# A change to a kernel

A Trainium2 kernel in raw Bass. Each change is traced through the code before it is run; then its result is given, and at the end why.

## The inputs

From the reference program:

~~~python
kernel_name = 'mk_gnn_ffn_d2_gnn_r16_1f936d'
~~~

The reference program's inputs, by name, type and shape:

~~~text
x: float32 [625, 512]
src: int32 [20000]
dst: int32 [20000]
L0_gnn_W_conv: float32 [512, 128]
L0_gnn_b_conv: float32 [128]
L0_gnn_W_lin: float32 [128, 512]
L0_gnn_b_lin: float32 [512]
L0_ffn_Wa: float32 [3, 160, 160]
L0_ffn_ba: float32 [3, 160]
L0_ffn_Ws: float32 [3, 160, 160]
L0_ffn_bs: float32 [3, 160]
L1_gnn_W: float32 [3, 512, 512]
L1_gnn_b: float32 [3, 512]
L1_ffn_Wr: float32 [15, 512]
L1_ffn_br: float32 [15]
L1_ffn_W1: float32 [16, 512, 2048]
L1_ffn_b1: float32 [16, 2048]
L1_ffn_W2: float32 [16, 2048, 512]
L1_ffn_b2: float32 [16, 512]
~~~

## The kernel

This version passes the check below. Parts that the changes do not touch are left out, as marked.

~~~python
from contextlib import ExitStack
import numpy as np
import concourse.bass as bass
from concourse import mybir
F32 = mybir.dt.float32
BF16 = mybir.dt.bfloat16
F16 = mybir.dt.float16
I32 = mybir.dt.int32
U32 = mybir.dt.uint32
ALU = mybir.AluOpType
ACT = mybir.ActivationFunctionType
AX = mybir.AxisListType
N_NODES, DIM, N_EDGES = 625, 512, 20000
NCH = 5
NC = N_NODES // NCH
KD = DIM // 128
HALF = (N_NODES + 1) // 2
NPAD = 2 * HALF
HALVES = ((0, HALF), (HALF, N_NODES))
EPS = 1e-5
RING = 4
GROUP = RING * NC
EG = N_EDGES // GROUP
# ... lines 24 to 28 left out
GM, GT = 128, GE - 128
CASES = 4
# ... lines 31 to 33 left out
NE, HID = 16, 2048
MH = HID // 128
SA, SB_ = 64, 32
ROWS = SA + SB_
FIXED = 2
MORE = (N_NODES - 1) // SA
# ... lines 40 to 46 stand in the diff
        ctx.enter_context(nc.allow_non_contiguous_dma(reason="small bias columns"))
        def sb(name, shape, dt=F32):
            return ctx.enter_context(nc.sbuf_tensor(name, shape, dt))
        def sem(name):
            return ctx.enter_context(nc.semaphore(name))
        w1_sb = [sb(f"w1_{b}", [128, KD, HID]) for b in range(2)]
        w2_sb = [sb(f"w2_{b}", [128, MH, DIM]) for b in range(2)]
        xs = sb("xs", [128, NCH, DIM])
        xn = sb("xn", [128, NCH, DIM])
        XT = sb("XT", [128, 4 * NPAD])
        H = sb("H", [128, NCH * DIM])
        FB = sb("FB", [128, 4 * NPAD])
        C = sb("C", [128, NCH, NPAD])
        G = sb("G", [128, KD * DIM])
        ident = sb("ident", [128, 128])
# ... lines 62 to 67 left out
        iota = sb("iota", [128, NPAD], F16)
# ... lines 69 to 81 left out
        small = sb("small", [128, 760])
        ranges = sb("ranges", [1, 3, NCH], I32)
        npairs_t = sb("npairs_t", [1, 1], I32)
        home = small[:, 728:744]
        thr = small[:, 640:656]
# ... lines 87 to 92 stand in the diff
        assert RING * (SW + DW) // 2 <= 1512
        loops = G[:, 0:NCH * NC].bitcast(BF16)
        ident16 = loops[0:NC, GROUP:GROUP + NC]
        wconv = H[:, 1880:1880 + DIM].rearrange("p (k n) -> p k n", k=KD)
# ... lines 97 to 122 left out
        fold = FB[:, DIM:DIM + 16]
        lgT = FB[:, 640:640 + N_NODES]
        wr_nat = XT[0:15, 1280:1280 + DIM]
        h_sb = H[:, 0:3 * DIM].rearrange("p (t n) -> p t n", t=3)
        xT = [H[:, 1536 + b * KD * SA:1536 + (b + 1) * KD * SA].rearrange("p (k s) -> p k s", k=KD) for b in range(2)]
# ... lines 128 to 145 stand in the diff
            names = " ".join(f"d{i}" for i in range(len(dims)))
            if len(dims) > 1:
                v = v.rearrange(f"p ({names}) -> p {names}", **{f"d{i}": d for i, d in enumerate(dims)})
            return v
        leaf = sv(150, NCH, NE)
        keys = sv(716, NCH)
        oh16 = small[:, 230:230 + NCH * NE // 2].bitcast(BF16).rearrange("p (c e) -> p c e", e=NE)
        s_edges, s_x, s_wconv, s_blin, s_cols = (sem(n) for n in ("edges_in", "x_in", "wconv_in", "blin_in", "cols_in"))
        s_wlin, s_ffnw, s_win, s_gw, s_bg2 = (sem(n) for n in ("wlin_in", "ffnw_in", "win_in", "gnnw_in", "bg2_in"))
        s_w1 = [sem(f"w1_in{b}") for b in range(2)]
        s_w2 = [[sem(f"w2_in{b}_{q}") for q in range(4)] for b in range(2)]
        s_iota, s_ident, s_rev, s_ones, s_loops, s_winz = (sem(n) for n in
            ("iota_ready", "ident_ready", "rev_ready", "ones_ready", "loops_ready", "win_cleared"))
        s_pool = sem("pool_chain")
        s_wz = sem("ffn_weights_cleared")
        s_dve = sem("dve_chain")
        s_var, s_std, s_ln = sem("var_ready"), sem("std_ready"), sem("layernorm_ready")
        s_tp, s_tpc = sem("transposed"), sem("transposed_copied")
        s_h0, s_h0c = sem("h0_ready"), sem("h0_copied")
        s_onehot, s_used = sem("onehot_ready"), sem("onehot_used")
        s_er, s_mm, s_ecol, s_mmrow, s_range = (sem(n) for n in ("edge_floats", "group_min_max", "edge_columns", "min_max_rows", "ranges_ready"))
        s_near, s_dhot, s_go = sem("square_distances"), sem("target_onehot_ready"), sem("group_start")
        s_blk, s_h0s = sem("block_counted"), sem("h0_scaled")
        s_sq, s_disc, s_ct, s_turned, s_A = (sem(n) for n in
            ("sqrt_degree_ready", "inverse_ready", "block_scaled", "block_turned", "adjacency_ready"))
        s_agg0, s_agg0c, s_lin, s_x1 = sem("agg0_ready"), sem("agg0_copied"), sem("lin_ready"), sem("x1_ready")
# ... lines 172 to 178 stand in the diff
        s_lg, s_oh, s_rank, s_table = (sem(n) for n in ("logits", "onehot16", "ranks", "table_ready"))
# ... lines 180 to 193 stand in the diff
        def rows16(n):
            return ((0, n // 16 * 16), (n // 16 * 16, n))
        n_ffnw = [0]
        @block.sync
        def _(sp):
            for i, e in enumerate((src, dst)):
                sp.dma_start(ei[:, i, :], e.rearrange("(g e) -> g e", e=GROUP)).then_inc(s_edges, 16)
            xv = x.rearrange("(c p) d -> p c d", p=NC)
            for a, b in rows16(NC):
                sp.dma_start(xs[a:b, :, :], xv[a:b]).then_inc(s_x, 16)
            sp.dma_start(wconv, Wconv.rearrange("(k p) n -> p k n", p=128)).then_inc(s_wconv, 16)
            sp.wait_ge(s_wz, 1)
            sp.dma_start(bconv_c[:, :], bconv.rearrange("(p a) -> p a", a=1)).then_inc(s_cols, 16)
            for l in range(2):
                sp.dma_start(bg_c[:, l, :], bg[l, :].rearrange("(k p) -> p k", p=128)).then_inc(s_cols, 16)
            sp.dma_start(br_b[0:NC, :], br.rearrange("(a n) -> a n", a=1).to_broadcast([NC, 15])).then_inc(s_cols, 16)
# ... lines 210 to 228 left out
            sp.wait_ge(s_winz, 1)
            for q, (w, b) in enumerate(((Wa, ba), (Ws, bs))):
                for s in range(2):
                    for f0, i0 in ((0, 0), (2, 35)):
                        for f in range(2):
                            r = 2 * (f0 + f) + s
                            sp.dma_start(win[r:r + 1, 2 * q + s, :], w[0, :, i0 + f:i0 + f + 1].rearrange("o a -> a o")).then_inc(s_win, 16)
                    sp.dma_start(win[8 + s:9 + s, 2 * q + s, :], b[0:1, :]).then_inc(s_win, 16)
            for b in range(2):
                for k in range(KD):
                    sp.dma_start(w1_sb[b][:, k, :], W1[b, k * 128:(k + 1) * 128, :]).then_inc(s_w1[b], 16)
                for q in range(4):
                    sp.dma_start(w2_sb[b][:, 4 * q:4 * q + 4, :],
                                 W2[b, q * DIM:(q + 1) * DIM, :].rearrange("(p m) n -> p m n", p=128)).then_inc(s_w2[b][q], 16)
            sp.wait_ge(s_blk, NCH)
            sp.dma_start(blin_b[0:NC, :], blin.rearrange("(a n) -> a n", a=1).to_broadcast([NC, DIM])).then_inc(s_blin, 16)
            sp.wait_ge(s_h0, 2)
            sp.dma_start(wlin, Wlin).then_inc(s_wlin, 16)
            sp.wait_ge(s_y3, 3)
            for l in range(3):
                if l:
                    sp.wait_ge(s_gh, NCH * l)
                sp.dma_start(Gw, Wg[l].rearrange("(k p) n -> p k n", p=128)).then_inc(s_gw, 16)
                if l == 0:
# ... lines 253 to 259 stand in the diff
                for b in range(2):
                    done = 2 * p + b + 1
                    e = sp.value_load(tab[0:1, bass.ds(done + 1, 1)], min_val=0, max_val=NE - 1)
                    for k in range(KD):
                        if k < KD - 1:
                            sp.wait_ge(s_w1u, (done - 1) * (KD - 1) + k + 1)
                        else:
                            sp.wait_ge(s_h, done * 2)
                        sp.dma_start(w1_sb[b][:, k, :], W1[bass.ds(e, 1), k * 128:(k + 1) * 128, :].rearrange("a p n -> (a p) n")).then_inc(s_w1[b], 16)
                    for q in range(4):
# ... lines 270 to 280 stand in the diff
            def link(ins):
                n[0] += 1
                ins.then_inc(s_pool, 1)
                pool.wait_ge(s_pool, n[0])
            nc.gpsimd.iota(iota_i[:, :], pattern=[[1, NPAD]], base=0, channel_multiplier=0).then_inc(s_iota, 1)
            nc.gpsimd.iota(part_i, pattern=[[0, 1]], base=0, channel_multiplier=1)
            nc.gpsimd.iota(rev_i, pattern=[[0, NCH * 4], [-1, 16]], base=16, channel_multiplier=0).then_inc(s_rev, 1)
# ... lines 288 to 297 left out
            nc.gpsimd.memset(S[:, :, NPAD:SW], 1.0).then_inc(s_ones, 1)
            link(nc.gpsimd.memset(loops[:, :], 0.0))
            nc.gpsimd.affine_select(out=ident16, in_=ident16, compare_op=ALU.not_equal, fill=1.0, base=0,
                                    pattern=[[-1, NC]], channel_multiplier=1).then_inc(s_loops, 1)
            nc.gpsimd.memset(G[:, 1024:1024 + 4 * GE], 0.0).then_inc(s_winz, 1)
            pool.wait_ge(s_blk, NCH)
# ... lines 304 to 309 stand in the diff
            def sqrt_var(batches=ALL_CHUNKS):
                for first, end in batches:
                    batch_no[0] += 1
                    act.wait_ge(s_var, batch_no[0])
                    nc.scalar.activation(rstd[0:NC, first:end], rstd[0:NC, first:end], ACT.Sqrt).then_inc(s_std, 1)
            tp_no = [0]
            def copy_chunk(c, bank):
                tp_no[0] += 1
                act.wait_ge(s_tp, tp_no[0])
                nc.scalar.activation(XTn[:, :, c * NC:(c + 1) * NC], P[:, bank, 0:KD * NC].rearrange("p (k n) -> p k n", k=KD),
                                     ACT.Copy).then_inc(s_tpc, 1)
# ... lines 321 to 326 left out
            def target_onehots(t):
# ... lines 328 to 331 left out
                with act.Fori(0, length) as u:
                    act.wait_ge(s_dhot, (base + u) * ACT_D + ACT_D)
                    act.sem_inc(s_go, 1)
# ... lines 335 to 402 left out
            nc.scalar.activation(lgT[:, 0:4 * NC], P[:, 7, 0:4 * NC], ACT.Copy).then_inc(s_lgc, 1)
            copy_chunk(4, 6)
            nc.scalar.activation(rstd[0:1, 0:1], ones[0:1, 0:1], ACT.Gelu)
            act.sem_inc(s_ycp, 1)
            act.wait_ge(s_table, 1)
            last = act.value_load(npairs_t[0:1, 0:1], min_val=NE // 2 - 1, max_val=MAX_PAIRS - 1)
            def tile_out(p, b, end=False):
                i = 2 * p + b
                more = end and b == 0
                act.wait_ge(s_bTc, i + 1)
# ... lines 413 to 419 left out
                if more:
                    act.wait_ge(s_hTB, 1)
                    for m in range(MH):
                        c = 4 * (m % 4) + m // 4
# ... lines 424 to 435 stand in the diff
            for b in range(2):
                tile_out(last, b, end=True)
        @block.tensor
        def _(pe):
# ... lines 440 to 444 left out
            for i in range(2):
                for j in range(RING):
                    at = (i * RING + j) * EG
# ... lines 448 to 450 left out
            for i in range(2):
                mm = nc.tensor.matmul(P[0:1, 7, i * EG:(i + 1) * EG], stats[0:EG, 0, i:i + 1], ident[0:EG, 0:EG], start=True, stop=True)
            mm.then_inc(s_mmrow, 1)
# ... lines 454 to 488 left out
            def conv_chunk(c, bank, at):
                pe.wait_ge(s_tpc, c + 1)
                for k in range(KD):
                    mm = nc.tensor.matmul(P[0:NC, bank, at:at + 128], XTn[:, k, c * NC:(c + 1) * NC],
# ... lines 493 to 498 left out
            for k in range(5):
                bank, at = (6, k * 128) if k < 4 else (7, 128)
# ... lines 501 to 529 left out
            for c in range(NCH):
                for i, (a, b) in enumerate(HALVES):
                    mm = nc.tensor.matmul(P[:, 2 + i, 0:b - a], h0[0:NC, c, :], C[0:NC, c, a:b], start=(c == 0), stop=(c == NCH - 1))
# ... lines 533 to 548 left out
            for g in range(4 * NT):
# ... lines 550 to 557 left out
                if layer == 0:
                    w = win[:, t, 0:GM] if t < CASES else win_tail.rearrange("p c n -> p (c n)")
                    mm = nc.tensor.matmul(bank, w, fT[:, a:b], start=True, stop=True)
                elif t < CASES:
                    tail = slice(t * GT, (t + 1) * GT)
                    nc.tensor.matmul(bank, wmid[:, t // 2, :], ffn_features(0, t)[:, a:b], start=True, stop=False)
                    mm = nc.tensor.matmul(bank, wmid[tail, 2, :], ffn_features(0, CASES)[tail, a:b], start=False, stop=True)
                else:
                    nc.tensor.matmul(bank, wmid[:, 4, :], ffn_features(0, CASES)[:, a:b], start=True, stop=False, skip_group_check=True)
                    for c in range(CASES):
                        mm = nc.tensor.matmul(P[c * GT:(c + 1) * GT, g % 8, 0:b - a], wmid[:, 3, c * GT:(c + 1) * GT],
                                              ffn_features(0, c)[:, a:b], start=False, stop=True, skip_group_check=True)
                mm.then_inc(s_fm, 1)
            for h, (a, b) in enumerate(HALVES):
# ... lines 572 to 574 left out
                for t in range(NT):
                    mm = nc.tensor.matmul(P[0:2 * CASES, 4 + h, 0:b - a], w3_T[:, t, :], ffn_features(1, t)[:, a:b],
# ... lines 577 to 586 left out
            def gnn_h(l, first=False):
                pe.wait_ge(s_gw, 16 * (l + 1))
                for c in range(NCH):
                    if first:
                        pe.wait_ge(s_tpc, NCH + c + 1)
                    for k in range(KD):
                        if not first and c == 0 and k in (0, KD - 1):
                            pe.wait_ge(s_gac, l * (2 * KD) - (2 if k == 0 else 0))
                        mm = nc.tensor.matmul(P[0:NC, c, :], XTn[:, k, c * NC:(c + 1) * NC], Gw[:, k, :], start=(k == 0), stop=(k == KD - 1))
                    mm.then_inc(s_gh, 1)
            gnn_h(0, first=True)
            with pe.Fori(0, 2) as l:
                for g in range(2 * KD):
                    m, (a, b) = g // 2, HALVES[g % 2]
                    for c in range(NCH):
                        if g == 0:
                            pe.wait_ge(s_ghc, l * NCH + c + 1)
                        mm = nc.tensor.matmul(P[:, (5 + g) % 8, 0:b - a], Hn[0:NC, c, m * 128:(m + 1) * 128], C[0:NC, c, a:b],
# ... lines 605 to 607 left out
            for t in range(NCH):
                for c in range(NCH):
                    if t == 0:
                        pe.wait_ge(s_ghc, 2 * NCH + c + 1)
                    mm = nc.tensor.matmul(P[0:NC, (5 + t) % 8, :], C[0:NC, c, t * NC:(t + 1) * NC], Hn[0:NC, c, :],
                                          start=(c == 0), stop=(c == NCH - 1))
                mm.then_inc(s_ga, 1)
            def logits(bank, a, b):
                for k in range(KD):
                    mm = nc.tensor.matmul(P[32 * k:32 * (k + 1), bank, 0:b - a], wr_T[:, k, :], XTn[:, k, a:b], start=True, stop=True)
# ... lines 618 to 620 left out
            for c in range(4):
                pe.wait_ge(s_ln, 3 * NCH + c + 1)
# ... lines 623 to 625 left out
            pe.wait_ge(s_ln, 4 * NCH)
# ... lines 627 to 639 left out
            for j in range(NCH):
                mm = nc.tensor.matmul(P[:, 6, (j + 1) * NE:(NCH + 1) * NE], ones16[0:NC, :],
                                      oh16[0:NC, j:j + 1, :].to_broadcast([NC, NCH - j, NE]), start=False, stop=(j == NCH - 1), skip_group_check=True)
            mm.then_inc(s_rank, 1)
            pe.wait_ge(s_b1, 16)
# ... lines 645 to 684 stand in the diff
                w1b = w1_sb[b][:, :, :].rearrange("p k (q n) -> p k q n", q=4)
                def first_a(h, k):
                    for g in range(2):
                        mm = nc.tensor.matmul(P[g * SA:(g + 1) * SA, h, :], xT[b][:, k, :], w1a[:, k, h, g],
                                              start=(k == 0), stop=(k == KD - 1))
                    if k == KD - 1:
                        mm.then_inc(s_h, 1)
                    elif h == 1:
                        mm.then_inc(s_w1u, 1)
                def first_b(k):
                    for g in range(4):
                        mm = nc.tensor.matmul(P[g * SB_:(g + 1) * SB_, 2, :], xTB[:, k, :], w1b[:, k, g],
                                              start=(k == 0), stop=(k == KD - 1))
                    if k == KD - 1:
                        mm.then_inc(s_hB, 1)
                def turn(to, h):
                    for j in range(4):
                        t = nc.tensor.transpose(P[:, to, j * 128:(j + 1) * 128], h_sb[:, h, j * 128:(j + 1) * 128], ident[:, :])
                    return t
                for k in range(KD):
# ... lines 705 to 711 stand in the diff
                        first_b(k)
# ... lines 713 to 732 stand in the diff
                            mm = nc.tensor.matmul(P[g * SA:(g + 1) * SA, 7, 0:256], hT[:, m, :], w2_sb[b][:, m, g * 256:(g + 1) * 256],
# ... lines 734 to 763 stand in the diff
                    mm.then_inc(s_l2B, 1)
# ... lines 765 to 785 stand in the diff
            def link(ins):
                n[0] += 1
                ins.then_inc(s_dve, 1)
                dve.wait_ge(s_dve, n[0])
            tt, ts, stt = nc.vector.tensor_tensor, nc.vector.tensor_scalar, nc.vector.scalar_tensor_tensor
            dve.wait_ge(s_edges, 32)
            link(nc.vector.tensor_copy(er, ei))
            dve.sem_inc(s_er, 1)
            nc.vector.tensor_reduce(stats[0:EG, 0, 0:1], er[:, 1, :], AX.X, ALU.min)
            nc.vector.tensor_reduce(stats[0:EG, 0, 1:2], er[:, 1, :], AX.X, ALU.max).then_inc(s_mm, 1)
# ... lines 796 to 804 left out
            first = iota[0:1, 0:NCH * NC].rearrange("p (t n) -> p t n", n=NC)[:, :, 0:1].to_broadcast([1, NCH, EG])
# ... lines 806 to 821 left out
            link(ts(cnt, cnt, 1.0, None, ALU.max))
            dve.wait_ge(s_ones, 3)
            link(nc.vector.tensor_tensor_scan(cum5, ones[0:1, 0:NCH], cnt, 0.0, ALU.mult, ALU.add))
            nc.vector.tensor_copy(ranges[0:1, 0, :], lo)
# ... lines 826 to 835 stand in the diff
                lo_g = dve.value_load(ranges[0:1, 0, t:t + 1], min_val=0, max_val=EG - 1)
                length = dve.value_load(ranges[0:1, 1, t:t + 1], min_val=1, max_val=EG)
                base = dve.value_load(ranges[0:1, 2, t:t + 1], min_val=0, max_val=NCH * EG)
                even = t * NC - t % 2
                with dve.Fori(0, length) as u:
# ... lines 841 to 850 left out
            def norm(chunk_ready=None, batches=ALL_CHUNKS):
                for first, end in batches:
                    for c in range(first, end):
                        if chunk_ready:
                            chunk_ready(c)
                        last = nc.vector.bn_stats(stats[0:NC, c, :], xs[0:NC, c, :])
                    link(last)
                    for c in range(first, end):
                        last = nc.vector.bn_aggr(mv[0:NC, c, :], stats[0:NC, c, :])
# ... lines 860 to 881 left out
            for c in range(NCH):
                last = tt(xs[0:NC, c, :], xs[0:NC, c, :], blin_b[0:NC, :], ALU.add)
# ... lines 884 to 919 left out
            ts(y3T[:, 0:HALF], P[0:2 * CASES, 4, 0:HALF], b3_c[:, 0:1], None, ALU.add).then_inc(s_y3c, 1)
# ... lines 921 to 935 left out
            tt(xs[0:NC, :, 128:160], xs[0:NC, :, 128:160], oh[0:NC].rearrange("p (c s) n -> p c (s n)", s=2), ALU.add)
            link(tt(xs[0:NC, :, 160:161], xs[0:NC, :, 160:161], car[0:NC, :].unsqueeze(2), ALU.add))
            norm()
            with dve.Fori(0, 3) as l:
                for c in range(NCH):
# ... lines 941 to 946 stand in the diff
                link(tt(xn[0:NC, c, :], P[0:NC, (5 + c) % 8, :], bg2_b[0:NC, :], ALU.add))
                stt(xs[0:NC, c, :], xn[0:NC, c, :], 0.0, xs[0:NC, c, :], ALU.max, ALU.add).then_inc(s_x3, 1)
                dve.wait_ge(s_x3, c + 1)
            norm(x3_chunk, LAST_CHUNKS)
            dve.wait_ge(s_lgT, 2)
            nc.vector.tensor_copy(lgT[:, 4 * NC:N_NODES], P[:, 0, 0:NC]).then_inc(s_lgc, 1)
# ... lines 953 to 959 left out
            for d in range(4):
# ... lines 961 to 963 left out
                if d == 0:
                    nc.vector.tensor_copy(right[:, :, :, 1], here)
                    link(ts(right[:, :, :, 0], here, -1.0, 1.0, ALU.mult, ALU.add))
                else:
# ... lines 968 to 973 stand in the diff
            cmpo = sv(518, TAB + 2 - NE, NE)
            more, last2, tmp = small[:, 744:750], small[:, 750:751], small[:, 752:756]
            ts(thr[:, :], iota[:, 0:16], float(SA), None, ALU.mult)
            dve.wait_ge(s_rank, 1)
# ... lines 978 to 998 left out
            tt(sel[0:NC], iota[0:NC, 0:SA].unsqueeze(1).to_broadcast([NC, NCH, SA]),
               le[0:NC, :].unsqueeze(2).to_broadcast([NC, NCH, SA]), ALU.is_equal).then_inc(s_sel, 1)
# ... lines 1001 to 1005 left out
            nc.vector.tensor_copy(eid[:, 0:NE], iota[:, 0:NE])
            link(nc.vector.tensor_reduce(tmp[:, 0:1], top[:, :], AX.X, ALU.add))
            link(tt(cmpo[:], cnt16[:, :].unsqueeze(1).to_broadcast([128, TAB + 2 - NE, NE]),
                    iota[:, 0:TAB + 2 - NE].unsqueeze(2).to_broadcast([128, TAB + 2 - NE, NE]), ALU.is_le))
# ... lines 1010 to 1016 stand in the diff
            link(nc.vector.tensor_reduce(tmp[:, 1:2], row, AX.X, ALU.add))
            link(tt(one, one, at2, ALU.subtract))
            tt(tmp[:, 2:3], tmp[:, 1:2], tmp[:, 0:1], ALU.subtract)
            link(tt(tmp[:, 3:4], last2, tmp[:, 0:1], ALU.subtract))
            link(stt(pos, one, tmp[:, 3:4], iota[:, 0:TAB + 2], ALU.mult, ALU.add))
            link(stt(eidf, one, tmp[:, 2:3], eid, ALU.mult, ALU.add))
            nc.vector.tensor_copy(tab[0:1, :], eidf[0:1, :]).then_inc(s_table, 1)
            link(ts(row, pos, float(NE), float(SB_), ALU.min, ALU.mult))
# ... lines 1025 to 1053 stand in the diff
                for t in range(2):
# ... lines 1055 to 1092 stand in the diff
def kernel(**inputs):
    import numpy as _np
    import concourse.bacc as _bacc
    from concourse import mybir as _mybir
# ... lines 1097 to 1107 left out
~~~

## The check

Each version is built for the chip and then run in the instruction-level simulator with its race detector on. The run must end, and the outputs must be finite and agree with the reference within bounds. A version can fail by a data race, a semaphore race, a deadlock, NaN or inf, wrong values, a read of memory that it has not written, or a refusal by the build. The simulator fills memory that was never written with NaN and refuses most reads of bytes that still belong to an earlier tile. The race detector takes semaphore waits and drains, with what follows from them, as order. Queue order serves between TensorE's matmuls and transposes, except in the row-tile case below; on another engine it does not order a compute instruction's write after an earlier compute instruction's read, whatever the distance. It also counts as data races, when nothing orders them, two engines on one PSUM bank and 32-partition quadrant, reads included; two matmuls from different row tiles of one tiling mode into one bank and quadrant; and two Pool instructions in which different Q7 cores both read or both write the same 16 partitions, the cores being counted from each operand's start partition. A wait on an engine's compute instruction covers its earlier compute instructions. Most reads of SBUF or PSUM bytes last written under another tensor's name are refused, padding included.

## Change 1, to the kernel above

~~~diff
--- before.py
+++ after.py
@@ -40,7 +40,7 @@
 MAX_PAIRS = NE // 2 + -(-MORE // 2)
 TAB = 2 * MAX_PAIRS
 ROUND = 12582912.0
-FREE_BANKS = ((0, 1), (2, 5), (3, 4), (6, 7))
+EMPTY = 8192.0
 def build(nc, x, src, dst, Wconv, bconv, Wlin, blin, Wa, ba, Ws, bs, Wg, bg, Wr, br, W1, b1, W2, b2, out):
     ctx = ExitStack()
     with ctx:
@@ -87,6 +87,7 @@
         tab = small[0:1, 684:684 + TAB + 2].bitcast(I32)
         offs = small[:, 518:518 + (TAB + 2) * NCH].rearrange("p (t c) -> p t c", c=NCH)
         P = ctx.enter_context(nc.psum_tensor("P", [128, 8, 512], F32))
+        x_dram = nc.dram_tensor("normed_rows", [N_NODES, DIM], F32, kind="Internal").ap()
         sqd = H[:, 1512:1512 + ACT_D * DW // 2].bitcast(BF16).rearrange("p (r n) -> p r n", r=ACT_D)
         S = H[:, 0:RING * SW // 2].bitcast(BF16).rearrange("p (r n) -> p r n", r=RING)
         D = H[:, RING * SW // 2:RING * (SW + DW) // 2].bitcast(BF16).rearrange("p (r n) -> p r n", r=RING)
@@ -128,18 +129,27 @@
         xTB = H[:, 2048:2048 + KD * SB_].rearrange("p (k s) -> p k s", k=KD)
         hT = FB[:, 0:MH * SA].rearrange("p (m s) -> p m s", m=MH)
         hTB = FB[:, MH * SA:MH * ROWS].rearrange("p (m s) -> p m s", m=MH)
-        y_sb = XT[:, 1024:1280]
-        y_sbB = XT[:, 1280:1280 + DIM]
+        y_sb = [XT[:, 1024 + b * 256:1280 + b * 256] for b in range(2)]
+        y_sbB = XT[:, 384:512]
         sel = XT[:, 1792:1792 + NCH * SA].rearrange("p (c s) -> p c s", c=NCH)
-        selB = XT[:, 0:NCH * SB_].rearrange("p (c s) -> p c s", c=NCH)
+        x_row = XT[:, 0:256]
+        x_rowB = XT[:, 256:384]
+        in_tile = C[:, :, :].rearrange("p c n -> p (c n)")[:, 0:(TAB + 2) * NCH].rearrange("p (t c) -> p t c", c=NCH)
+        tok_tile = C[:, :, :].rearrange("p c n -> p (c n)")[:, 160:160 + (TAB + 2) * NCH].rearrange("p (t c) -> p t c", c=NCH)
+        slots = C[:, :, :].rearrange("p c n -> p (c n)")[:, 320:320 + NCH * SA].rearrange("p (c s) -> p c s", c=NCH)
+        slotsB = C[:, :, :].rearrange("p c n -> p (c n)")[:, 640:640 + NCH * SB_].rearrange("p (c s) -> p c s", c=NCH)
+        rows_f = C[:, :, :].rearrange("p c n -> p (c n)")[:, 800:800 + 2 * (TAB + 2)].rearrange("p (a t) -> p a t", a=2)
+        rows_i = C[:, :, :].rearrange("p c n -> p (c n)")[:, 860:860 + 2 * (TAB + 2)].bitcast(I32).rearrange("p (a t) -> p a t", a=2)
+        row_in, row_out = (C[:, :, :].rearrange("p c n -> p (c n)")[:, 920 + i:921 + i].bitcast(I32) for i in range(2))
+        row_inB, row_outB = (C[:, :, :].rearrange("p c n -> p (c n)")[:, 922 + i:923 + i].bitcast(I32) for i in range(2))
+        spos = C[:, :, :].rearrange("p c n -> p (c n)")[:, 930:930 + NCH]
         b1_nat = G[0:4 * NE, 0:DIM]
-        b1T = G[:, 512:768]
-        bT = [G[:, 768 + b * MH:768 + (b + 1) * MH] for b in range(2)]
-        b2_sb = G[0:NE, 1024:1024 + DIM]
-        bsel = G[0:NE, 1536:1536 + SA]
-        maps = C[:, :, :].rearrange("p c n -> p (c n)")
-        key_row, slot_of, slot_ofB = (maps[:, i * NPAD:i * NPAD + N_NODES] for i in range(3))
-        part, part64, part32, part_t = (small[:, 756 + i:757 + i] for i in range(4))
+        b1T = G[:, 512:512 + NE * (MH + 1)].rearrange("p (e m) -> p e m", e=NE)
+        b1T_flat = G[:, 512:512 + NE * (MH + 1)]
+        bT = [G[:, 800 + b * (MH + 1):800 + (b + 1) * (MH + 1)] for b in range(2)]
+        b2_rows = G[:, 1024:1024 + DIM]
+        part, half_of, quarter_of, part_t = (small[:, 756 + i:757 + i] for i in range(4))
+        token = small[:, 721:721 + NCH]
         def sv(at, *dims):
             n = int(np.prod(dims))
             v = small[:, at:at + n]
@@ -172,7 +182,7 @@
         s_feat, s_fT, s_fTc, s_wmid, s_wmidc = (sem(n) for n in ("feat_ready", "featT", "featT_copied", "wmid_T", "wmid_copied"))
         s_fm, s_fd, s_fa, s_y3 = sem("ffn_mm"), sem("ffn_dve_copied"), sem("ffn_act_copied"), sem("ffn_out_ready")
         s_fTz = sem("inputs_cleared")
-        s_sel, s_selB = sem("tile_selector_ready"), sem("more_selector_ready")
+        s_sel = sem("tile0_selector_ready")
         s_y3c, s_wint = sem("ffn_out_copied"), sem("win_tail_copied")
         s_xsum = sem("x1_plus_norm")
         s_gh, s_ghc, s_ga, s_gac, s_x3 = (sem(n) for n in ("gnn_h", "gnn_h_copied", "gnn_agg", "gnn_agg_copied", "x3_ready"))
@@ -180,14 +190,17 @@
         s_wrz, s_fold, s_lgT, s_lgc = (sem(n) for n in ("router_cleared", "fold_ready", "logits_by_feature", "logits_copied"))
         s_b2, s_b1, s_b1T, s_b1Tc = (sem(n) for n in
             ("b2_in", "b1_in", "b1_transposed", "b1_copied"))
-        s_krow, s_slot, s_bsel, s_comb, s_add = (sem(n) for n in
-            ("key_rows", "slot_map_ready", "bias_selector_ready", "rows_combined", "rows_added"))
+        s_b2z, s_xst, s_ost, s_slots, s_rows, s_idx = (sem(n) for n in
+            ("b2_cleared", "normed_stored", "x3_stored", "slots_ready", "slot_rows", "row_numbers"))
+        s_xr, s_xrB, s_rowB = sem("tile_rows_in"), sem("more_rows_in"), sem("more_cleared")
+        s_yst, s_ystB = [sem(f"tile_out_stored{b}") for b in range(2)], sem("more_out_stored")
+        s_ycpB, s_rin = sem("more_out_copied"), sem("row_numbers_picked")
+        s_xrow, s_xrowc = sem("tile0_rows"), sem("tile0_rows_copied")
         s_xT, s_xTc = sem("tile_transposed"), sem("tile_copied")
         s_h, s_hc, s_hT, s_gelu, s_l2 = (sem(n) for n in ("hidden_bank", "hidden_copied", "hidden_transposed", "gelu_done", "expert_out"))
         s_bTc, s_ycp, s_w1u = sem("tile_bias_copied"), sem("y_copied"), sem("w1_rows_used")
         s_xTB, s_xTBc, s_hB, s_hBc, s_hTB, s_geluB, s_l2B = (sem(n) for n in ("more_transposed",
             "more_copied", "more_hidden", "more_hidden_copied", "more_hidden_transposed", "more_gelu", "more_out"))
-        s_fin, s_out = sem("final_ready"), sem("out_stored")
         block = ctx.enter_context(nc.Block())
         ALL_CHUNKS = ((0, NCH),)
         LAST_CHUNKS = ((0, 3), (3, 4), (4, 5))
@@ -253,7 +266,15 @@
                     sp.dma_start(bg2_b[0:NC, :], bg[2:3, :].to_broadcast([NC, DIM])).then_inc(s_bg2, 16)
             sp.wait_ge(s_gh, NCH * 3)
             sp.dma_start(b1_nat, b1.rearrange("e (q n) -> (e q) n", q=4)).then_inc(s_b1, 16)
-            sp.dma_start(b2_sb, b2).then_inc(s_b2, 16)
+            sp.wait_ge(s_b2z, 1)
+            sp.dma_start(b2_rows[0:NE, :], b2).then_inc(s_b2, 16)
+            for c in range(NCH):
+                sp.wait_ge(s_x3, c + 1)
+                for a, b in rows16(NC):
+                    sp.dma_start(out[c * NC + a:c * NC + b, :], xs[a:b, c, :]).then_inc(s_ost, 16)
+                sp.wait_ge(s_ln, 3 * NCH + c + 1)
+                for a, b in rows16(NC):
+                    sp.dma_start(x_dram[c * NC + a:c * NC + b, :], xn[a:b, c, :]).then_inc(s_xst, 16)
             sp.wait_ge(s_table, 1)
             last = sp.value_load(npairs_t[0:1, 0:1], min_val=NE // 2 - 1, max_val=MAX_PAIRS - 1)
             with sp.Fori(0, last) as p:
@@ -270,11 +291,6 @@
                         sp.wait_ge(s_l2, 4 * (done - 1) + q + 1)
                         sp.dma_start(w2_sb[b][:, 4 * q:4 * q + 4, :],
                                      W2[bass.ds(e, 1), q * DIM:(q + 1) * DIM, :].rearrange("a (p m) n -> p (a m) n", p=128)).then_inc(s_w2[b][q], 16)
-            for c in range(NCH):
-                sp.wait_ge(s_fin, c + 1)
-                for i, (a, b) in enumerate(rows16(NC)):
-                    sp.dma_start(out[c * NC + a:c * NC + b, :], xs[a:b, c, :]).then_inc(s_out, 16)
-            sp.wait_ge(s_out, 16 * 2 * NCH)
         @block.gpsimd
         def _(pool):
             n = [0]
@@ -304,6 +320,54 @@
             nc.gpsimd.memset(fT, 0.0).then_inc(s_fTz, 1)
             pool.wait_ge(s_fTc, 1)
             nc.gpsimd.tensor_tensor(xs[0:NC, :, :], xs[0:NC, :, :], xn[0:NC, :, :], ALU.add).then_inc(s_xsum, 1)
+            pool.wait_ge(s_gh, NCH * 3)
+            nc.gpsimd.memset(b2_rows, 0.0).then_inc(s_b2z, 1)
+            pool.sem_inc(s_yst[0], 16)
+            pool.sem_inc(s_yst[1], 16)
+            pool.wait_ge(s_xst, 16 * 2 * NCH)
+            pool.wait_ge(s_table, 1)
+            last = pool.value_load(npairs_t[0:1, 0:1], min_val=NE // 2 - 1, max_val=MAX_PAIRS - 1)
+            pool.wait_ge(s_idx, 2)
+            def pick(to, which, i, count):
+                nc.gpsimd.tensor_copy(to, rows_i[:, which, bass.ds(i, 1)]).then_inc(s_rin, 1)
+                pool.wait_ge(s_rin, count)
+            def gather(i, count):
+                pick(row_in, 0, i, count)
+                nc.gpsimd.indirect_dma_start(out=x_row, out_offset=None, in_=x_dram.rearrange("t (g n) -> (t g) n", g=2),
+                                             in_offset=bass.IndirectOffsetOnAxis(ap=row_in, axis=0),
+                                             bounds_check=2 * N_NODES - 1, oob_is_err=False).then_inc(s_xr, 16)
+            def scatter(i, b, count):
+                pick(row_out, 0, i, count)
+                nc.gpsimd.indirect_dma_start(out=out.rearrange("t (g n) -> (t g) n", g=2),
+                                             out_offset=bass.IndirectOffsetOnAxis(ap=row_out, axis=0), in_=y_sb[b], in_offset=None,
+                                             bounds_check=2 * N_NODES - 1, oob_is_err=False, compute_op=ALU.add).then_inc(s_yst[b], 16)
+            pool.wait_ge(s_xT, 1)
+            gather(1, 1)
+            pick(row_inB, 1, 2 * last, 2)
+            pool.wait_ge(s_rowB, 1)
+            nc.gpsimd.indirect_dma_start(out=x_rowB, out_offset=None, in_=x_dram.rearrange("t (g n) -> (t g) n", g=4),
+                                         in_offset=bass.IndirectOffsetOnAxis(ap=row_inB, axis=0),
+                                         bounds_check=4 * N_NODES - 1, oob_is_err=False).then_inc(s_xrB, 16)
+            pool.wait_ge(s_ost, 16 * 2 * NCH)
+            with pool.Fori(0, last) as p:
+                for b in range(2):
+                    i = 2 * p + b
+                    pool.wait_ge(s_xT, i + 2)
+                    gather(i + 2, 2 * i + 3)
+                    pool.wait_ge(s_ycp, i + 2)
+                    scatter(i, b, 2 * i + 4)
+            pool.wait_ge(s_ycp, 2 * last + 2)
+            scatter(2 * last, 0, 4 * last + 3)
+            pick(row_outB, 1, 2 * last, 4 * last + 4)
+            pool.wait_ge(s_ycpB, 1)
+            nc.gpsimd.indirect_dma_start(out=out.rearrange("t (g n) -> (t g) n", g=4),
+                                         out_offset=bass.IndirectOffsetOnAxis(ap=row_outB, axis=0), in_=y_sbB, in_offset=None,
+                                         bounds_check=4 * N_NODES - 1, oob_is_err=False, compute_op=ALU.add).then_inc(s_ystB, 16)
+            pool.wait_ge(s_ycp, 2 * last + 3)
+            scatter(2 * last + 1, 1, 4 * last + 5)
+            for b in range(2):
+                pool.wait_ge(s_yst[b], 16 * last + 32)
+            pool.wait_ge(s_ystB, 16)
         @block.scalar
         def _(act):
             batch_no = [0]
@@ -424,12 +488,12 @@
                         g = nc.scalar.activation(hTB[:, m, :], P[:, 0, c * SB_:(c + 1) * SB_], ACT.Gelu, bias=bT[b][:, m:m + 1])
                         if m % 4 == 3:
                             g.then_inc(s_geluB, 1)
+                act.wait_ge(s_yst[b], 16 * p + 16)
                 act.wait_ge(s_l2, 4 * i + 4)
+                nc.scalar.activation(y_sb[b], P[:, 7, 0:256], ACT.Copy).then_inc(s_ycp, 1)
                 if more:
                     act.wait_ge(s_l2B, 1)
-                    for g in range(4):
-                        nc.scalar.activation(y_sbB[g * SB_:(g + 1) * SB_, g * 128:(g + 1) * 128], P[g * SB_:(g + 1) * SB_, 5, 0:128], ACT.Copy)
-                nc.scalar.activation(y_sb, P[:, 7, 0:256], ACT.Copy).then_inc(s_ycp, 1)
+                    nc.scalar.activation(y_sbB, P[:, 5, 0:128], ACT.Copy).then_inc(s_ycpB, 1)
             with act.Fori(0, last) as p:
                 for b in range(2):
                     tile_out(p, b)
@@ -645,40 +709,31 @@
             for r in range(4):
                 t = nc.tensor.transpose(P[:, 5, r * 4 * NE:(r + 1) * 4 * NE], b1_nat.rearrange("p (n r) -> p r n", r=4)[:, r, :], ident[0:4 * NE, 0:4 * NE])
             t.then_inc(s_b1T, 1)
-            def select(i):
-                pe.wait_ge(s_sel, i + 1)
-                for k in range(KD):
-                    for c in range(NCH):
-                        mm = nc.tensor.matmul(P[:, 6, k * SA:(k + 1) * SA], xn[0:NC, c, k * 128:(k + 1) * 128], sel[0:NC, c, :],
-                                              start=(c == 0), stop=(c == NCH - 1))
-                mm.then_inc(s_xT, 1)
+            def turn_rows(i):
+                for j in range(2):
+                    t = nc.tensor.transpose(P[:, 6, 256 + j * 128:256 + (j + 1) * 128], x_row[:, j * 128:(j + 1) * 128], ident[:, :])
+                t.then_inc(s_xT, 1)
             keep_warm(4, xn[0:NC, 0, :], bank=4)
-            select(0)
+            pe.wait_ge(s_sel, 1)
             for c in range(NCH):
-                mm = nc.tensor.matmul(P[:, 2 + 2 * (c // 4), (c % 4) * NC:(c % 4 + 1) * NC], keys[0:NC, c:c + 1].to_broadcast([NC, 128]),
-                                      ident[0:NC, 0:NC], start=True, stop=True)
-            mm.then_inc(s_krow, 1)
-            pe.wait_ge(s_b2, 16)
+                for g in range(2):
+                    mm = nc.tensor.matmul(P[g * SA:(g + 1) * SA, 6, 0:256], sel[0:NC, c, :], xn[0:NC, c, g * 256:(g + 1) * 256],
+                                          start=(c == 0), stop=(c == NCH - 1))
+            mm.then_inc(s_xrow, 1)
+            pe.wait_ge(s_xrowc, 1)
+            turn_rows(0)
+            pe.wait_ge(s_slots, 1)
+            for which, n, at in ((0, SA, slots), (1, SB_, slotsB)):
+                for c in range(NCH):
+                    mm = nc.tensor.matmul(P[:, 7, which * 32:which * 32 + TAB + 2],
+                                          at[0:NC, c, :].unsqueeze(1).to_broadcast([NC, 128 // n, n]), tok_tile[0:NC, :, c],
+                                          start=(c == 0), stop=(c == NCH - 1))
+            mm.then_inc(s_rows, 1)
             pe.wait_ge(s_table, 1)
             last = pe.value_load(npairs_t[0:1, 0:1], min_val=NE // 2 - 1, max_val=MAX_PAIRS - 1)
-            def combine(c, banks, more=False):
-                for g in range(2):
-                    mm = nc.tensor.matmul(P[0:NC, banks[g], 0:256], slot_of[g * SA:(g + 1) * SA, c * NC:(c + 1) * NC],
-                                          y_sb[g * SA:(g + 1) * SA, :], start=True, stop=not more, skip_group_check=more)
-                if more:
-                    for g in range(2):
-                        mm = nc.tensor.matmul(P[0:NC, banks[g], 0:256], slot_ofB[:, c * NC:(c + 1) * NC],
-                                              y_sbB[:, g * 256:(g + 1) * 256], start=False, stop=True, skip_group_check=True)
-                mm.then_inc(s_comb, 1)
             def tile(p, b, end=False):
                 i = 2 * p + b
                 more = end and b == 0
-                def combine_last(c):
-                    if c == 0:
-                        pe.wait_ge(s_slot, i + 1)
-                        pe.wait_ge(s_ycp, i + 1)
-                    pe.wait_ge(s_add, 5 * i + c + 1)
-                    combine(c, (2, 5), more=end and b == 1)
                 pe.wait_ge(s_xTc, i + 1)
                 pe.wait_ge(s_w1[b], 16 * KD * (p + 1))
                 w1a = w1_sb[b][:, :, :].rearrange("p k (h g n) -> p k h g n", h=2, g=2)
@@ -705,7 +760,6 @@
                     first_a(0, k)
                 if more:
                     pe.wait_ge(s_xTBc, 1)
-                    pe.wait_ge(s_add, 5 * i + 1)
                 for k in range(KD):
                     first_a(1, k)
                     if more:
@@ -713,20 +767,18 @@
                     if k == 0:
                         pe.wait_ge(s_hc, 2 * i + 1)
                         turn(3, 0).then_inc(s_hT, 1)
-                if not more:
-                    combine_last(0)
+                pe.wait_ge(s_bTc, i + 1)
+                pe.wait_ge(s_ycp, i + 1)
+                for g in range(2):
+                    nc.tensor.matmul(P[g * SA:(g + 1) * SA, 7, 0:256], bT[b][:, MH:MH + 1].to_broadcast([128, SA]),
+                                     b2_rows[:, g * 256:(g + 1) * 256], start=True, stop=False)
+                if not (end and b):
+                    pe.wait_ge(s_xr, 16 * i + 16)
+                    turn_rows(i + 1)
                 pe.wait_ge(s_hc, 2 * i + 2)
                 turn(4, 1).then_inc(s_hT, 1)
-                if not (end and b):
-                    select(i + 1)
-                if not more:
-                    combine_last(1)
                 def second_a(q):
                     pe.wait_ge(s_w2[b][q], 16 * (p + 1))
-                    if q == 0:
-                        pe.wait_ge(s_bsel, i + 1)
-                        for g in range(2):
-                            nc.tensor.matmul(P[g * SA:(g + 1) * SA, 7, 0:256], bsel, b2_sb[:, g * 256:(g + 1) * 256], start=True, stop=False)
                     pe.wait_ge(s_gelu, 4 * i + q + 1)
                     for m in range(4 * q, 4 * q + 4):
                         for g in range(2):
@@ -734,30 +786,22 @@
                                                   start=False, stop=(m == MH - 1))
                     mm.then_inc(s_l2, 1)
                 def second_b(q):
+                    pe.wait_ge(s_geluB, q + 1)
                     if q == 0:
                         for g in range(4):
-                            nc.tensor.matmul(P[g * SB_:(g + 1) * SB_, 5, 0:128], bsel[:, 0:SB_], b2_sb[:, g * 128:(g + 1) * 128], start=True, stop=False)
-                    pe.wait_ge(s_geluB, q + 1)
+                            nc.tensor.matmul(P[g * SB_:(g + 1) * SB_, 5, 0:128], bT[b][:, MH:MH + 1].to_broadcast([128, SB_]),
+                                             b2_rows[:, g * 128:(g + 1) * 128], start=True, stop=False)
                     for m in range(4 * q, 4 * q + 4):
                         for g in range(4):
                             mm = nc.tensor.matmul(P[g * SB_:(g + 1) * SB_, 5, 0:128], hTB[:, m, :], w2_sb[b][:, m, g * 128:(g + 1) * 128],
                                                   start=False, stop=(m == MH - 1))
                     return mm
-                pe.wait_ge(s_ycp, i + 1)
                 second_a(0)
                 if more:
                     pe.wait_ge(s_hBc, 1)
                     turn(0, 2).then_inc(s_hTB, 1)
-                    combine_last(0)
                 for q in range(1, 4):
-                    if not more:
-                        combine_last(q + 1)
-                    elif q == 3:
-                        pe.wait_ge(s_add, 5 * i + 6)
                     second_a(q)
-                    if more and q < 3:
-                        combine_last(2 * q - 1)
-                        combine_last(2 * q)
                 if more:
                     for q in range(4):
                         mm = second_b(q)
@@ -765,21 +809,12 @@
             with pe.Fori(0, last) as p:
                 for b in range(2):
                     tile(p, b)
-            pe.wait_ge(s_selB, 1)
-            for k in range(KD):
-                for c in range(NCH):
-                    t = nc.tensor.matmul(P[:, 1, k * SB_:(k + 1) * SB_], xn[0:NC, c, k * 128:(k + 1) * 128], selB[0:NC, c, :],
-                                         start=(c == 0), stop=(c == NCH - 1))
+            pe.wait_ge(s_xrB, 16)
+            pe.wait_ge(s_hc, 4 * last)
+            t = nc.tensor.transpose(P[:, 1, 0:128], x_rowB, ident[:, :])
             t.then_inc(s_xTB, 1)
             for b in range(2):
                 tile(last, b, end=True)
-            pe.wait_ge(s_slot, 2 * last + 3)
-            pe.wait_ge(s_ycp, 2 * last + 3)
-            pe.wait_ge(s_add, 10 * last + 11)
-            for c in range(NCH):
-                if c == 4:
-                    pe.wait_ge(s_fin, 1)
-                combine(c, FREE_BANKS[c % 4])
         @block.vector
         def _(dve):
             n = [0]
@@ -826,10 +861,6 @@
             nc.vector.tensor_copy(ranges[0:1, 1, :], cnt)
             tt(ranges[0:1, 2, :], cum5, cnt, ALU.subtract).then_inc(s_range, 1)
             dve.wait_ge(s_range, 1)
-            link(ts(part_t, part, float(SA), None, ALU.is_ge))
-            link(stt(part64, part_t, -float(SA), part, ALU.mult, ALU.add))
-            link(ts(part_t, part64, float(SB_), None, ALU.is_ge))
-            link(stt(part32, part_t, -float(SB_), part64, ALU.mult, ALU.add))
             dve.sem_inc(s_used, RING)
             dve.sem_inc(s_dhot, ACT_D)
             def onehots(t):
@@ -941,6 +972,13 @@
                     dve.wait_ge(s_gh, l * NCH + c + 1)
                     ts(Hn[0:NC, c, :], P[0:NC, c, :], dis_c[0:NC, c:c + 1], None, ALU.mult).then_inc(s_ghc, 1)
             nc.vector.tensor_reduce(fold, ident[:, :].rearrange("p (k o) -> p o k", k=4)[:, 0:16, :], AX.X, ALU.add).then_inc(s_fold, 1)
+            link(ts(part_t, part, 32.0, None, ALU.is_ge))
+            ts(half_of, part, 64.0, -2.0, ALU.is_ge, ALU.add)
+            link(stt(quarter_of, part, 64.0, part_t, ALU.is_ge, ALU.add))
+            link(stt(quarter_of, part, 96.0, quarter_of, ALU.is_ge, ALU.add))
+            link(ts(quarter_of, quarter_of, -4.0, None, ALU.add))
+            link(ts(token, iota[:, 0:NCH], float(NC), part, ALU.mult, ALU.add))
+            ts(token, token, 1.0, None, ALU.add)
             dve.wait_ge(s_bg2, 16)
             def x3_chunk(c):
                 dve.wait_ge(s_ga, 4 * KD + c + 1)
@@ -968,6 +1006,7 @@
                     link(tt(right[:, :, :, 1], level[d][0:NC], here, ALU.mult))
                     link(tt(right[:, :, :, 0], level[d][0:NC], right[:, :, :, 1], ALU.subtract))
             nc.vector.tensor_copy(oh16[0:NC], leaf[0:NC]).then_inc(s_oh, 1)
+            nc.vector.memset(x_rowB, 0.0).then_inc(s_rowB, 1)
             cnt16, top, big, cap, jump, extra = (sv(230 + 16 * i, NE) for i in (3, 4, 5, 6, 7, 8))
             cmp, val, le = sv(374, NE, MORE), sv(518, NCH, NE), keys
             eid, pos, row, one, cmpq = (small[:, 374 + 28 * i:374 + 28 * (i + 1)] for i in range(5))
@@ -1010,7 +1049,7 @@
             link(nc.vector.tensor_reduce(eid[:, NE:TAB + 2], cmpo[:], AX.X, ALU.add))
             link(ts(eid, eid, float(NE - 1), None, ALU.min))
             at2 = cmpq
-            eidf, slotA, slotB = eid, pos, row
+            eidf = eid
             link(ts(at2, iota[:, 0:TAB + 2], last2, None, ALU.is_equal))
             ts(one, iota[:, 0:TAB + 2], tmp[:, 0:1], None, ALU.is_equal)
             link(tt(row, eid, at2, ALU.mult))
@@ -1025,29 +1064,35 @@
             link(stt(one, pos, float(SA), row, ALU.mult, ALU.add))
             link(tt(offs[0:NC], keys[0:NC, :].unsqueeze(1).to_broadcast([NC, TAB + 2, NCH]),
                     one[0:NC, :].unsqueeze(2).to_broadcast([NC, TAB + 2, NCH]), ALU.subtract))
-            def selector(to, n, i, first):
-                off = small[0:NC, bass.ds(518 + i * NCH, NCH)]
-                return tt(to[0:NC], iota[0:NC, first:first + n].unsqueeze(1).to_broadcast([NC, NCH, n]),
-                          off.unsqueeze(2).to_broadcast([NC, NCH, n]), ALU.is_equal)
             dve.wait_ge(s_b1T, 1)
-            nc.vector.tensor_copy(b1T.rearrange("p (e r) -> p r e", r=4), P[:, 5, 0:256].rearrange("p (r e) -> p r e", r=4)).then_inc(s_b1Tc, 1)
+            nc.vector.tensor_copy(b1T[:, :, 0:MH].rearrange("p e (q r) -> p e q r", r=4),
+                                  P[:, 5, 0:256].rearrange("p (r e q) -> p e q r", r=4, q=4))
+            nc.vector.tensor_copy(b1T[:, :, MH], ident[:, 0:NE]).then_inc(s_b1Tc, 1)
             def copy_inputs(i, b):
                 dve.wait_ge(s_xT, i + 1)
-                nc.vector.tensor_copy(xT[b], P[:, 6, 0:KD * SA].rearrange("p (k s) -> p k s", k=KD)).then_inc(s_xTc, 1)
+                nc.vector.tensor_copy(xT[b].rearrange("p (g j) s -> p j g s", g=2),
+                                      P[:, 6, 256:512].rearrange("p (j g s) -> p j g s", j=2, g=2)).then_inc(s_xTc, 1)
             dve.wait_ge(s_table, 1)
+            dve.wait_ge(s_xrow, 1)
+            nc.vector.tensor_copy(x_row, P[:, 6, 0:256]).then_inc(s_xrowc, 1)
             copy_inputs(0, 0)
-            selector(sel, SA, 1, 0).then_inc(s_sel, 1)
+            link(ts(in_tile[0:NC], offs[0:NC], 0.0, None, ALU.is_ge))
+            link(stt(in_tile[0:NC], offs[0:NC], float(ROWS), in_tile[0:NC], ALU.is_lt, ALU.mult))
+            link(tt(offs[0:NC], offs[0:NC], in_tile[0:NC], ALU.mult))
+            link(nc.vector.tensor_reduce(spos[0:NC, :], offs[0:NC].rearrange("p t c -> p c t"), AX.X, ALU.add))
+            tt(tok_tile[0:NC], in_tile[0:NC], token[0:NC, :].unsqueeze(1).to_broadcast([NC, TAB + 2, NCH]), ALU.mult)
+            tt(slots[0:NC], iota[0:NC, 0:SA].unsqueeze(1).to_broadcast([NC, NCH, SA]),
+               spos[0:NC, :].unsqueeze(2).to_broadcast([NC, NCH, SA]), ALU.is_equal)
+            tt(slotsB[0:NC], iota[0:NC, SA:ROWS].unsqueeze(1).to_broadcast([NC, NCH, SB_]),
+               spos[0:NC, :].unsqueeze(2).to_broadcast([NC, NCH, SB_]), ALU.is_equal).then_inc(s_slots, 1)
+            dve.wait_ge(s_rows, 1)
+            for which, per, of in ((0, 2.0, half_of), (1, 4.0, quarter_of)):
+                v = P[:, 7, which * 32:which * 32 + TAB + 2]
+                link(ts(rows_f[:, which, :], v, 0.5, EMPTY, ALU.is_lt, ALU.mult))
+                link(stt(rows_f[:, which, :], v, per, rows_f[:, which, :], ALU.mult, ALU.add))
+                ts(rows_i[:, which, :], rows_f[:, which, :], of, None, ALU.add).then_inc(s_idx, 1)
             dve.wait_ge(s_b1Tc, 1)
             last = dve.value_load(npairs_t[0:1, 0:1], min_val=NE // 2 - 1, max_val=MAX_PAIRS - 1)
-            dve.wait_ge(s_krow, 1)
-            nc.vector.tensor_copy(key_row[:, 0:4 * NC], P[:, 2, 0:4 * NC])
-            link(nc.vector.tensor_copy(key_row[:, 4 * NC:N_NODES], P[:, 4, 0:NC]))
-            ts(slotA, one, part64, None, ALU.add)
-            ts(slotB, one, part32, float(SA), ALU.add, ALU.add)
-            nc.vector.memset(XT[:, 1024:1280 + DIM], 0.0)
-            link(nc.vector.memset(slot_of, 0.0))
-            dve.sem_inc(s_slot, 1)
-            dve.sem_inc(s_add, 1)
             def tile_copies(p, b, end=False):
                 i = 2 * p + b
                 e = dve.value_load(tab[0:1, bass.ds(i, 1)], min_val=0, max_val=NE - 1)
@@ -1055,38 +1100,19 @@
                     dve.wait_ge(s_h, 2 * i + t + 1)
                     nc.vector.tensor_copy(h_sb[:, t, :].rearrange("p (r n) -> p r n", r=4), P[:, t, :].rearrange("p (n r) -> p r n", r=4)).then_inc(s_hc, 1)
                     if t == 0:
-                        nc.vector.tensor_copy(bT[b], b1T[:, bass.ds(e * MH, MH)]).then_inc(s_bTc, 1)
-                        ts(bsel, part[0:NE, :].to_broadcast([NE, SA]), eidf[0:NE, bass.ds(i, 1)], None, ALU.is_equal).then_inc(s_bsel, 1)
+                        nc.vector.tensor_copy(bT[b], b1T_flat[:, bass.ds(e * (MH + 1), MH + 1)]).then_inc(s_bTc, 1)
                 if end and b == 0:
                     dve.wait_ge(s_hB, 1)
                     nc.vector.tensor_copy(h_sb[:, 2, :].rearrange("p (r n) -> p r n", r=4), P[:, 2, :].rearrange("p (n r) -> p r n", r=4)).then_inc(s_hBc, 1)
                 if not (end and b):
                     copy_inputs(i + 1, 1 - b)
-                    if not (end and b == 0):
-                        selector(sel, SA, i + 2, 0).then_inc(s_sel, 1)
-                for c in range(NCH):
-                    dve.wait_ge(s_comb, 5 * i + c + 1)
-                    for g in range(2):
-                        half = xs[0:NC, c, g * 256:(g + 1) * 256]
-                        add = tt(half, half, P[0:NC, (2, 5)[g], 0:256], ALU.add)
-                    add.then_inc(s_add, 1)
-                if end and b == 0:
-                    ts(slot_ofB, key_row, slotB[:, bass.ds(i, 1)], None, ALU.is_equal)
-                ts(slot_of, key_row, slotA[:, bass.ds(i, 1)], None, ALU.is_equal).then_inc(s_slot, 1)
             with dve.Fori(0, last) as p:
                 for b in range(2):
                     tile_copies(p, b)
-            selector(selB, SB_, 2 * last, SA).then_inc(s_selB, 1)
             dve.wait_ge(s_xTB, 1)
             nc.vector.tensor_copy(xTB, P[:, 1, 0:KD * SB_].rearrange("p (k s) -> p k s", k=KD)).then_inc(s_xTBc, 1)
             for b in range(2):
                 tile_copies(last, b, end=True)
-            for c in range(NCH):
-                dve.wait_ge(s_comb, 10 * last + 11 + c)
-                for g in range(2):
-                    half = xs[0:NC, c, g * 256:(g + 1) * 256]
-                    add = tt(half, half, P[0:NC, FREE_BANKS[c % 4][g], 0:256], ALU.add)
-                add.then_inc(s_fin, 1)
 _INS = ["x", "src", "dst", "L0_gnn_W_conv", "L0_gnn_b_conv", "L0_gnn_W_lin", "L0_gnn_b_lin", "L0_ffn_Wa", "L0_ffn_ba",
         "L0_ffn_Ws", "L0_ffn_bs", "L1_gnn_W", "L1_gnn_b", "L1_ffn_Wr", "L1_ffn_br", "L1_ffn_W1", "L1_ffn_b1",
         "L1_ffn_W2", "L1_ffn_b2"]
~~~

### Trace

1. Diff, in order.
 - `FREE_BANKS` goes; `EMPTY = 8192.0` arrives.
 - New DRAM tensor `x_dram`.
 - Views are re-laid: `y_sb` becomes two, `x_row`/`x_rowB` in `XT`, index buffers in `C`, `b1T` with stride 17, `bT` of 17 columns, `b2_rows = G[:, 1024:1536]` on 128 partitions, `half_of`/`quarter_of`/`token` in `small`.
 - Semaphores for slot maps and final sums go; gather, scatter and row-number semaphores arrive.
 - Sync: waits `s_b2z`, loads `b2_rows[0:NE]` (`s_b2`), stores xs to `out` and xn to `x_dram`; the final store goes.
 - Pool: clears `b2_rows`, picks row numbers, gathers and scatter-adds.
 - Scalar: waits `s_yst[b]`, copies bank 7 into `y_sb[b]`, bank 5 into `y_sbB`.
 - Tensor: tile 0 rows by selector in bank 6, later tiles by transposes, slot numbers in bank 7, bias through `bT` column 16 and `b2_rows`; `select`, `combine` and their waits go, `pe.wait_ge(s_b2, 16)` and the wait on `s_bsel` included.
 - Vector: row-number arithmetic, new bias copy, no `bsel`, no output adds.

2. Layout. MORE = 624//64 = 9, MAX_PAIRS = 8+5 = 13, TAB = 26, so 28 columns. In `C`: in_tile 0:140, tok_tile 160:300, slots 320:640, slotsB 640:800, rows_f 800:856, rows_i 860:916, row numbers 920:924, spos 930:935. They are disjoint and below 5*626 = 3130. In `G`: b1T 512:784, bT 800:834, b2_rows 1024:1536. In `XT`: x_row 0:256, x_rowB 256:384, y_sbB 384:512, y_sb 1024:1536, sel 1792:2112. No overlap among those live together.

3. Row numbers. Token value is 125c+p+1. `half_of` is (p>=64)-2, so the half row is 2(t+1)-2+g = 2t+g. `quarter_of` is 0..3 minus 4, giving 4t+q. An empty slot gives 8192 plus a small negative number, beyond 1249 and 2499, and is skipped. The arithmetic is right.

4. Transposes. `turn_rows` puts feature g*256+j*128+d of slot s at column 256+j*128+g*64+s; the copy stores it under k = 2g+j. Right. `x_rowB` transposed gives column q*32+s, matching `xTB`. Every x_row byte is written by tile 0's copy, and `x_rowB` is zeroed before `s_rowB`, so skipped gather rows hold finite data.

5. Gather order. `gather(1,1)` waits `s_xT >= 1`, after `turn_rows(0)` has read x_row. In the loop, i=0 waits for 2, gathers tile 2; i=2*last-1 gathers tile 2*last+1. Tile i waits `s_xr >= 16*i+16`, which is gather i+1. Each next gather follows the transpose of the previous one, so `row_in` and `x_row` are both guarded. `x_dram` is covered by `s_xst >= 160`: ten stores of 16.

6. Scatter counts. `s_ycp` starts at 1 by the Scalar increment, so tile i makes it i+2, matching Pool's wait. `s_yst[b]` starts at 16; Scalar waits 16p+16, hence scatter p-1 of that b; the end waits 16*last+32, matching last+1 scatters plus 16. `s_rin` runs 1, 2, then 2i+3 and 2i+4, ending at 4*last+5. No count is short. Is `row_out` free when picked again? The scatter of 2*last-1 is followed by the pick for 2*last with only `s_ycp >= 2*last+2` between, which proves scatter 2*last-2 and not 2*last-1. If the scatter reads its offsets late, this is unordered; the lines do not settle when it reads them. Open as a possible race.

7. Key ranges. `in_tile` accepts offsets 0..95. Home bases are 96 apart, but positions 16 and up are 64 apart (`pos*SA` plus `min(pos,16)*32`). With two or more extra tiles in use, a key at base 1600+5 has offset 69 for position 16 and 5 for position 17; both count, `spos` becomes 74, and the token is lost. Whether the drawn input has two extras is not visible. A possible wrong value, met only on such inputs.

8. Banks. Vector reads bank 7 for row numbers, then PE writes the bias there in tile 0. `s_ycp >= 1` alone would not cover this, but `pe.wait_ge(s_bTc, i + 1)` waits on a later Vector instruction. Closed. Bank 6 is rewritten for tile i+1 after `s_xTc >= i+1`. Bank 1 for the larger tile follows `s_hc >= 4*last`, and `first_a(1,k)` follows `s_xTBc`. The two column tiles of the selector matmul lie in different quadrants, so their `start` flags do not clear each other, per the Trainium skill's PSUM page.

9. Bias operand: who writes `b2_rows` before its first read? Pool runs `memset(b2_rows, 0.0).then_inc(s_b2z, 1)`. Sync waits `s_b2z` and issues `sp.dma_start(b2_rows[0:NE, :], b2).then_inc(s_b2, 16)`. The reader is PE in tile 0:
 `nc.tensor.matmul(P[g * SA:(g + 1) * SA, 7, 0:256], bT[b][:, MH:MH + 1].to_broadcast([128, SA]), b2_rows[:, g * 256:(g + 1) * 256], ...)`.
 Its waits are `s_xTc`, `s_w1[b]`, `s_hc`, `s_bTc`, `s_ycp`.

10. Does one of those imply `s_b2 >= 16`? `s_xTc`, `s_hc` and `s_bTc` are Vector copies of PE results and of b1; b1 has its own `s_b1`. `s_w1[b]` counts the expert loads issued far earlier. `s_ycp >= 1` is a plain Scalar increment. `s_table` and `s_slots` come from routing arithmetic on xn. Sync itself never waits on `s_b2`; its subsequent stores to `out` and `x_dram` have their own semaphores. The Trainium skill's DMA page says completion is not FIFO per issuing engine, and PE waits for none of those totals before this bias matmul. In any case PE first waits on gathered rows (`s_xr`) after this bias matmul.

11. Could another visible wait serve? The old code had `pe.wait_ge(s_b2, 16)` just before `s_table`; the diff deletes it and adds none. The new Pool, Scalar and Vector lines contain none. Left-out lines belong to unchanged parts, which had that PE wait for this purpose; nothing printed there touches `b2_rows`. The DMA write of partitions 0..15 and the PE read of all 128 are therefore unordered. Even a DMA that lands in time is reported, since the detector goes by waits.

12. Weighing. The unordered b2 load against tile 0's bias matmul stands on every schedule and needs no special input. The `row_out` reuse is the same class but was left open in step 6; the 96-wide tile test depends on the routing. The layouts of step 2 hold and no count of step 6 is short. The forecast is a data race on `b2_rows`.

Verdict before the run: it fails with a data race (chance of passing: 7 in 100).

### Result

The version was refused by the build.

~~~text
AssertionError: matmul: the stationary operand (lhsT) lowers to [[3130, 125], [0, 2], [1, 64]], which must be a [K, M] pattern with exactly one free dimension (got 3 dims including the partition dim); slice or rearrange lhsT so its free dims merge (the compiler back end: "RHS AP can only have one free dimension")
  line 1131, in kernel: build(nc, *args)
  line 502, in build: @block.tensor
  line 728, in _: mm = nc.tensor.matmul(P[:, 7, which * 32:which * 32 + TAB + 2],
~~~

## Why change 1 failed

Another version passed the same check. Against the failing version (the hunks that bear on the fault; 5 others are left out):

~~~diff
--- before.py
+++ after.py
@@ -725,12 +728,14 @@
             pe.wait_ge(s_slots, 1)
             for which, n, at in ((0, SA, slots), (1, SB_, slotsB)):
                 for c in range(NCH):
-                    mm = nc.tensor.matmul(P[:, 7, which * 32:which * 32 + TAB + 2],
-                                          at[0:NC, c, :].unsqueeze(1).to_broadcast([NC, 128 // n, n]), tok_tile[0:NC, :, c],
-                                          start=(c == 0), stop=(c == NCH - 1))
+                    for g in range(128 // n):
+                        mm = nc.tensor.matmul(P[g * n:(g + 1) * n, 7, which * 32:which * 32 + TAB + 2], at[0:NC, c, :],
+                                              tok_tile[0:NC, :, c], start=(c == 0), stop=(c == NCH - 1), skip_group_check=True)
             mm.then_inc(s_rows, 1)
             pe.wait_ge(s_table, 1)
             last = pe.value_load(npairs_t[0:1, 0:1], min_val=NE // 2 - 1, max_val=MAX_PAIRS - 1)
+            pe.wait_ge(s_b2z, 1)
+            pe.wait_ge(s_b2, 16)
             def tile(p, b, end=False):
                 i = 2 * p + b
                 more = end and b == 0
~~~

The decisive rule comes from the message: the stationary operand of a matmul must lower to a [K, M] pattern with exactly one free dimension.

The row-number matmul passes `at[0:NC, c, :].unsqueeze(1).to_broadcast([NC, 128 // n, n])` as that operand. On the first trip `n` is `SA` = 64 and `at` is `slots`. One row of `C` holds 5 * 626 = 3130 elements, so partitions step `[3130, 125]`. The repeat adds `[0, 2]` and the slots add `[1, 64]`. A step of 0 over a run of 64 cannot merge into one pair, so two free dimensions remain and the builder asserts. The `slotsB` trip would fail alike, with a repeat of 4 over 32.

The repair loops `for g in range(128 // n)`, passes plain `at[0:NC, c, :]`, and writes `P[g * n:(g + 1) * n, 7, ...]`. Each operand then has one free dimension, and the groups of 64 or 32 output partitions receive the same copies that the broadcast intended. This is a cure: the same sums are formed by more matmuls. The bias operand `bT[b][:, MH:MH + 1].to_broadcast([128, SA])` repeats a single column and lowers to one free dimension, like the stationary `keys[0:NC, c:c + 1].to_broadcast([NC, 128])` of the first kernel, which passed.

On a chip. The build refuses this version, so no program exists and nothing reaches a chip.

The trace in hindsight. Step 8 visited bank 7 but only asked who orders its accesses; no step lowered the new stationary operand. `at[0:NC, c, :].unsqueeze(1).to_broadcast([NC, 128 // n, n])` was assumed legal. Its shape [125, 2, 64], with step 0 outside step 1, shows two free dimensions that cannot merge. The passing kernel's three-dimensional broadcast, `oh16[...].to_broadcast([NC, NCH - j, NE])`, is a moving operand and gives no cover.

Step 12 held that the `b2_rows` race stands on every schedule and made it the forecast, yet a build refusal precedes any schedule. Steps 9 to 11 did find a missing order in the printed code: the passing version adds `pe.wait_ge(s_b2, 16)`. That race was not run. The `row_out` doubt of step 6 was not run either, and the printed hunks do not show whether the passing version settles it. Step 7's arithmetic stands (69 and 5 sum to 74), but whether such keys occur is not printed; the printed hunks of the repair, which passed on the check's inputs, do not change `in_tile`.

To carry over. When a change replicates a matmul's stationary operand by broadcast, write out its [step, count] pairs and check that exactly one free dimension remains: a repeated single column does, a repeated run of several elements does not. Do this before weighing races.
